# A change to a kernel

A Trainium2 kernel in raw Bass. Each change is traced through the code before it is run; then its result is given, and at the end why.

## The inputs

From the reference program:

~~~python
kernel_name = 'mk_vit_tower_postln_d2_tok_img1024_r4_90ddb8'
~~~

The reference program's inputs, by name, type and shape:

~~~text
x: float32 [64, 3, 128, 128]
L0_tok_Wp: float32 [256, 768]
L0_tok_b: float32 [256]
L0_attn_wq: float32 [256, 256]
L0_attn_wk: float32 [256, 256]
L0_attn_wv: float32 [256, 256]
L0_attn_wo: float32 [256, 256]
L0_ffn_w1: float32 [1024, 256]
L0_ffn_b1: float32 [1024]
L0_ffn_w2: float32 [256, 1024]
L0_ffn_b2: float32 [256]
L1_attn_Wq: float32 [16, 256, 64]
L1_attn_Wk: float32 [16, 256, 64]
L1_attn_Wv: float32 [16, 256, 64]
L1_attn_proj_w: float32 [256, 1024]
L1_attn_proj_b: float32 [256]
L1_ffn_Wg: float32 [8, 256]
L1_ffn_W1: float32 [8, 1024, 256]
L1_ffn_b1: float32 [8, 1024]
L1_ffn_Wo: float32 [256, 512]
L1_ffn_bo: float32 [256]
~~~

## The kernel

This version passes the check below. Parts that the changes do not touch are left out, as marked.

~~~python
from contextlib import ExitStack
import numpy as np
import concourse.bass as bass
from concourse import mybir
F32 = mybir.dt.float32
BF16 = mybir.dt.bfloat16
U32 = mybir.dt.uint32
ALU = mybir.AluOpType
ACT = mybir.ActivationFunctionType
AX = mybir.AxisListType
P = 128
IMAGES, TOK, DIM = 64, 64, 256
# ... lines 13 to 16 left out
DC = DIM // P
# ... lines 18 to 24 left out
EXPERTS, FF = 8, 512
# ... lines 26 to 31 left out
def wait(eng, sem, value):
    if not isinstance(value, int) or value > 0:
        eng.wait_ge(sem, value)
# ... lines 35 to 53 left out
def build(nc, A, out, upto=9):
    ctx = ExitStack()
    with ctx:
# ... lines 57 to 71 left out
        with ExitStack() as mlp:
# ... lines 73 to 76 left out
            embed_and_rotary_attention(nc, A, S)
            if upto >= 2:
                quantised_mlp(nc, A, S)
        if upto >= 3:
            S["h_rows"] = nc.dram_tensor("h_rows", (TOKENS, DIM), F32, kind="Internal").ap()
            S.update(wg=sb("wg", [P, DC * EXPERTS]), logit=sb("logit", [P, TILES, EXPERTS]))
            cross_head_attention(nc, A, S)
        if upto >= 4:
            experts(nc, A, S, out)
        else:
            store_h(nc, S, out)
def store_h(nc, S, out):
    stored = S["sem"]("stored")
    with nc.Block() as block:
        @block.sync
        def _(sp):
            sp.dma_start(out.rearrange("(t p) d -> p t d", p=P), S["h"][:, :, :]).then_inc(stored, 16)
            sp.wait_ge(stored, 16)
def embed_and_rotary_attention(nc, A, S):
# ... lines 96 to 101 left out
    with ExitStack() as c:
# ... lines 103 to 133 left out
        top = sb("top", [P, HEADS0])
# ... lines 135 to 154 left out
        w_hi, w_lo, setup_dve, setup_pool = sem("w_hi"), sem("w_lo"), sem("setup_dve"), sem("setup_pool")
# ... lines 156 to 180 left out
        with nc.Block() as block:
            @block.sync
            def _(sp):
                sp.dma_start(whole["wp"][:, :], A["wp"]).then_inc(weights_in, 16)
                sp.dma_start(patches[:, 0:FIRST, :], A["patches"][:, 0:FIRST, :]).then_inc(first_in, 16)
                for name in ("wqkv", "wo"):
                    sp.dma_start(whole[name][:, :], A[name]).then_inc(weights_in, 16)
                sp.wait_ge(weights_in, 48)
                sp.wait_ge(consts_in, 16 * CONSTANTS)
                for part in range(4):
                    if part >= 2:
                        sp.wait_ge(x_split, 2 * (part - 1) * PT)
                    place = part % 2 * PT
                    skip = FIRST if part == 0 else 0
                    sp.dma_start(patches[:, place + skip:place + PT, :],
                                 A["patches"][:, part * PT + skip:(part + 1) * PT, :]
                                 ).then_inc(patches_in[part], 16)
                    if part == 0:
                        for dst, name in ((w1f, "w1"), (w2f, "w2"), (S["b1"], "b1"), (S["b2"], "b2")):
                            sp.dma_start(dst[:, :], A[name]).then_inc(mlp_in, 16)
            @block.scalar
            def _(act):
                for dst, name in ((ident, "ident"), (posb, "pos"), (tokb, "tok_b"), (rope_c, "rope_c"),
                                  (rope_s, "rope_s"), (mask_f, "mask0")):
                    act.dma_start(dst[:, :], A[name]).then_inc(consts_in, 16)
                act.wait_ge(weights_in, 48)
                for name in ("wp", "wqkv", "wo"):
                    nc.scalar.copy(parts[name][0][:, :], whole[name][:, :]).then_inc(w_hi, 1)
                act.wait_ge(consts_in, 16 * CONSTANTS)
                nc.scalar.copy(mask[:, :], mask_f[:, :])
                nc.scalar.copy(ident_bf[:, :], ident[:, :]).then_inc(w_hi, 1)
# ... lines 212 to 249 left out
            def _(pool):
# ... lines 251 to 265 left out
                def split(t, part):
# ... lines 267 to 270 left out
                    nc.gpsimd.tensor_tensor(x_lo[:, :], src, x_hi[:, :],
                                            ALU.subtract).then_inc(x_split, 1)
# ... lines 273 to 305 left out
            def _(dve):
                dve.wait_ge(weights_in, 48)
                for n, name in enumerate(("wp", "wqkv", "wo")):
                    dve.wait_ge(w_hi, n + 1)
                    nc.vector.tensor_tensor(parts[name][1][:, :], whole[name][:, :], parts[name][0][:, :],
                                            ALU.subtract).then_inc(w_lo, 1)
                dve.wait_ge(consts_in, 16 * CONSTANTS)
                nc.vector.tensor_tensor(posb[:, :], posb[:, :], tokb[:, :], ALU.add).then_inc(setup_dve, 1)
                def largest(n):
                    nc.vector.tensor_reduce(wmax[:, n:n + 1], (w1f, w2f)[n][:, :], AX.X, ALU.max,
# ... lines 316 to 323 left out
                def quantise(n):
# ... lines 325 to 328 left out
                    nc.vector.tensor_scalar(q[:, :, :].rearrange("p a b -> p (a b)"), w[:, :], ROUND, None,
                                            ALU.subtract).then_inc(setup_dve, 1)
# ... lines 331 to 335 left out
                def normalise(t):
                    wait(dve, rstd_ready, 2 * t + 2)
                    nc.vector.tensor_scalar(h[:, t, :], h[:, t, :], mv[:, 0:1], rstd[:, 0:1],
                                            ALU.subtract, ALU.mult).then_inc(ln_ready, 1)
                    wait(dve, ln_ready, t + 1)
                    nc.vector.tensor_reduce(amax[:, bass.ds(t, 1)] if not isinstance(t, int) else amax[:, t:t + 1],
                                            h[:, t, :], AX.X, ALU.max,
                                            apply_absolute_value=True)
                def body(t, par, _):
                    if on(t - 2, N):
                        wait(dve, aT_hi_ready, t - 1)
                        wait(dve, wo_done, t - 2)
                        nc.vector.tensor_tensor(aT_lo[:, :], ps_t[:, 0:DIM], aT_hi[:, :],
                                                ALU.subtract).then_inc(aT_lo_ready, 1)
                    if on(t, N):
                        wait(dve, hT_hi_ready, t + 1)
                        wait(dve, v_done, t)
                        nc.vector.tensor_tensor(hT_lo[:, :], tr[:, :], hT_hi[:, :],
                                                ALU.subtract).then_inc(hT_lo_ready, 1)
                    if on(t - 1, N):
                        s4 = ps_s.rearrange("p bank half (a b) -> p (bank half) a b", b=TOK)
                        t3 = top[:, :].rearrange("p (j a) -> p j a", j=4)
                        wait(dve, scores_done, t)
                        nc.vector.tensor_reduce(t3, s4, AX.X, ALU.max).then_inc(shift_ready, 1)
                        wait(dve, shift_ready, 2 * t - 1)
                        wait(dve, probs_ready, t - 1)
                        nc.vector.tensor_tensor(shifted[:, :].rearrange("p (j a b) -> p j a b", j=4, b=TOK), s4,
                                                t3.unsqueeze(3).to_broadcast([P, 4, 4, TOK]),
                                                ALU.subtract).then_inc(shift_ready, 1)
# ... lines 365 to 426 left out
            def _(pe):
# ... lines 428 to 503 left out
                pe.wait_ge(w_lo, 1)
                embed(0)
                pe.wait_ge(consts_in, 16 * CONSTANTS)
                pe.wait_ge(w_hi, 4)
                pe.wait_ge(w_lo, 3)
# ... lines 509 to 512 left out
def quantised_mlp(nc, A, S):
# ... lines 514 to 519 left out
    with ExitStack() as c:
# ... lines 521 to 540 left out
        def quantise(eng, unit, n):
# ... lines 542 to 546 left out
            unit.tensor_scalar(xq[:, :], rounding[:, :], ROUND, None, ALU.subtract).then_inc(s["xq_ready"], 1)
        with nc.Block() as block:
# ... lines 549 to 576 left out
            def _(dve):
                def scales(col, data, w, mx, all_, done):
                    nc.vector.tensor_reduce(col[:, 0:1], data, AX.X, ALU.max).then_inc(s[mx], 1)
# ... lines 580 to 594 left out
                def largest(n):
                    for f in range(0, HC, 2):
                        wait(dve, s["gelu_ready"], HC * n + f + 2)
                        col = n * 4 + f // 2
                        nc.vector.tensor_reduce(hmax[:, bass.ds(col, 1)], hidden[:, f:f + 2, bass.ts(n, W)],
                                                AX.XY, ALU.max, apply_absolute_value=True).then_inc(s["hmax_ready"], 1)
# ... lines 601 to 627 left out
                def normalise(t):
                    wait(dve, s["mlp_rstd"], 2 * t + 2)
                    nc.vector.tensor_scalar(h[:, t, :], h[:, t, :], mv[:, 0:1], rstd[:, 0:1],
                                            ALU.subtract, ALU.mult).then_inc(s["mlp_norm"], 1)
# ... lines 632 to 697 left out
def cross_head_attention(nc, A, S):
# ... lines 699 to 706 left out
    QKV = 3 * HEADS1 * DK1
    OC = HEADS1 * DK1 // P
    with ExitStack() as c:
# ... lines 710 to 714 left out
        w_hi, w_lo = sb("wqkv1_hi", [P, DC * QKV], BF16), sb("wqkv1_lo", [P, DC * QKV], BF16)
        wp_hi, wp_lo = sb("wp1_hi", [P, OC * DIM], BF16), sb("wp1_lo", [P, OC * DIM], BF16)
        stage = qkv[1][:, :, :, :, :].rearrange("p x g i t -> p (x g i t)")
        stage_w = stage[:, 0:DC * QKV].rearrange("p (kk n) -> p kk n", kk=DC)
        stage_p = stage[:, DC * QKV:DC * QKV + OC * DIM]
        def weights(n, w, p):
            if n == 3:
                return p
            w = w.rearrange("p (kk n) -> p kk n", kk=DC) if len(w.shape) == 2 else w
            return w[:, :, n * QKV // 3:(n + 1) * QKV // 3]
        mask = sb("mask1", [P, 512], BF16)
        mask_f = sb("mask1_f", [P, 512])
        bp = sb("bp", [P, DIM])
        hs = sb("hs", [P, 2, DIM])
        hT_hi = [sb(f"h1T_hi{u}", [P, DC, MACRO], BF16) for u in range(2)]
        hT_lo = [sb(f"h1T_lo{u}", [P, DC, MACRO], BF16) for u in range(2)]
        top = sb("top1", [P, 8])
        sums = sb("sums1", [P, 8])
        inv = sb("inv1", [P, 8])
        shifted = sb("shifted1", [P, 512])
        probs = sb("probs1", [P, 512])
        normed = sb("normed1", [P, 512])
        probsT = sb("probsT1", [P, 512])
        vdiag = sb("vdiag", [P, 8, P])
        oT_hi, oT_lo = sb("oT_hi", [P, OC, P], BF16), sb("oT_lo", [P, OC, P], BF16)
        g_rows, g_rowsT = sb("g_rows", [P, DIM]), sb("g_rowsT", [P, DIM])
        ps_tr = ps("ps_tr1", [P, DC, MACRO])
        ps_p = [ps(f"ps_p{u}", [P, 2, MACRO]) for u in range(2)]
        ps_s = ps("ps_s1", [P, 512])
        ps_t = ps("ps_t1", [P, 512])
        ps_v = ps("ps_v1", [P, 512])
        ps_o = ps("ps_o1", [P, 512])
        ps_y = ps("ps_y1", [P, 512])
# ... lines 748 to 754 stand in the diff
        def rows(m):
            return h[:, 2 * m:2 * m + 2, :] if isinstance(m, int) else h[:, bass.ts(m, 2), :]
        def sequence(eng, body):
            body(0, 0)
            body(1, 1)
            with eng.Fori(1, M // 2 - 1) as pair:
                body(2 * pair, 0)
                body(2 * pair + 1, 1)
            for m in range(M - 2, M + 2):
                body(m, m % 2)
        with nc.Block() as block:
            @block.sync
            def _(sp):
                for n in range(4):
                    if n == 1:
                        sp.dma_start(S["wg"][:, :], A["wg"]).then_inc(s["a1_consts"], 16)
                        sp.dma_start(bp[:, :], A["bp"]).then_inc(s["a1_consts"], 16)
                        sp.dma_start(mask_f[:, :], A["mask1"]).then_inc(s["a1_consts"], 16)
                    sp.dma_start(weights(n, stage_w, stage_p),
                                 weights(n, A["wqkv1"], A["wp1"])).then_inc(w_in[n], 16)
                with sp.Fori(0, TILES) as j:
                    sp.wait_ge(s["a1_norm"], j + 1)
                    sp.dma_start(S["h_rows"][bass.ts(j, P), :], h[:, j, :]).then_inc(s["h_out"], 16)
                sp.wait_ge(s["h_out"], 16 * TILES)
            def slot_index(m, u):
                return 4 * (m - 1) + u
# ... lines 781 to 785 left out
            def _(act):
                def high(n):
                    act.wait_ge(w_in[n], 16)
                    nc.scalar.copy(weights(n, w_hi[:, :], wp_hi[:, :]),
                                   weights(n, stage_w, stage_p)).then_inc(s["a1_w_hi"], 1)
                def transposed(m, par):
                    wait(act, s["a1_tr_done"], m + 1)
                    wait(act, s["proj_done"], R * (m - 1))
                    nc.scalar.copy(hT_hi[par][:, :, :], ps_tr[:, :, :]).then_inc(s["a1_hT_hi"], 1)
                def evacuate(m, par, r):
                    wait(act, s["proj_done"], R * m + r + 1)
                    if r == 0:
                        wait(act, s["a1_vT_done"], 4 * (m - 1))
                        if isinstance(m, int) and m == 1:
                            act.wait_ge(s["a1_w_lo"], 4)
                    i = 4 * (r % 4)
                    nc.scalar.copy(qkv[par][0:64, r // 4, :, i:i + 3:2, :].rearrange("p g a t -> p a g t"),
                                   ps_p[r % 2][0:64, :, :].rearrange("p a (g t) -> p a g t", t=4)
                                   ).then_inc(s["proj_act"], 1)
                def body(m, par):
                    for u in range(4):
                        k = slot_index(m, u)
                        if u % 2 and on(gate_index(m, u - 1), TILES):
                            wait(act, s["g_trans"], gate_index(m, u - 1) + 1)
                            nc.scalar.copy(g_rowsT[:, :], ps_y[:, DIM:2 * DIM]).then_inc(s["g_hT"], 1)
                        if on(m, M):
                            evacuate(m, par, 3 * u)
# ... lines 813 to 819 stand in the diff
                        if on(k - 1, UNITS):
                            wait(act, s["a1_pT_done"], k)
                            wait(act, s["a1_pv"], k - 1)
                            nc.scalar.copy(probsT[:, :], ps_t[:, :]).then_inc(s["a1_pT"], 1)
                        if on(m, M):
                            evacuate(m, par, 3 * u + 1)
                        if on(k - 1, UNITS):
                            wait(act, s["a1_pv"], k)
                            if (u - 1) % 2 == 0:
                                wait(act, s["a1_out"], 2 * m - 3 + (u + 1) // 2)
                            src = ps_o[:, :].rearrange("p (ca m two t) -> p two m ca t", ca=8, two=2, t=4)
                            half = slice(64 * ((u - 1) % 2), 64 * ((u - 1) % 2) + 64)
                            dst = oT_hi[:, :, half].rearrange("p m (ca pp t) -> p pp m ca t", pp=2, t=4)
                            for pp in range(2):
                                for ip in range(2):
                                    ins = nc.scalar.copy(dst[64 * ip:64 * ip + 64, pp], src[64 * pp:64 * pp + 64, ip])
                            ins.then_inc(s["oT_hi_ready"], 1)
                        if on(k, UNITS):
                            wait(act, s["a1_vT_done"], k + 1)
                            wait(act, s["a1_pv"], k)
                            nc.scalar.copy(vdiag[0:64, :, 0:64],
                                           ps_v[0:64, :].rearrange("p (a d) -> p a d", d=64)
                                           ).then_inc(s["vdiag_act"], 1)
                        if on(m, M):
                            evacuate(m, par, 3 * u + 2)
                        if u == 1 and on(m + 1, M):
# ... lines 846 to 888 left out
            def _(dve):
                def low(n):
                    dve.wait_ge(s["a1_w_hi"], n + 1)
                    nc.vector.tensor_tensor(weights(n, w_lo[:, :], wp_lo[:, :]),
                                            weights(n, stage_w, stage_p),
                                            weights(n, w_hi[:, :], wp_hi[:, :]),
                                            ALU.subtract).then_inc(s["a1_w_lo"], 1)
                def transposed(m, par):
                    wait(dve, s["a1_hT_hi"], m + 1)
                    wait(dve, s["proj_done"], R * (m - 1))
                    nc.vector.tensor_tensor(hT_lo[par][:, :, :], ps_tr[:, :, :], hT_hi[par][:, :, :],
                                            ALU.subtract).then_inc(s["a1_hT_lo"], 1)
                def evacuate(m, par, r):
                    wait(dve, s["proj_done"], R * m + r + 1)
                    if r == 0:
                        wait(dve, s["a1_vT_done"], 4 * (m - 1))
                    i = 4 * (r % 4) + 1
                    nc.vector.tensor_copy(qkv[par][0:64, r // 4, :, i:i + 3:2, :].rearrange("p g a t -> p a g t"),
                                          ps_p[r % 2][64:128, :, :].rearrange("p a (g t) -> p a g t", t=4)
                                          ).then_inc(s["proj_dve"], 1)
                def gate(j):
                    wait(dve, s["g_logit"], j + 1)
                    nc.vector.tensor_copy(S["logit"][:, bass.ds(j, 1), :].rearrange("p a e -> p (a e)"),
                                          ps_y[:, DIM:DIM + EXPERTS])
                def body(m, par):
                    for u in range(4):
                        k = slot_index(m, u)
# ... lines 916 to 923 stand in the diff
                                                    ALU.subtract).then_inc(s["a1_shift"], 1)
                        if on(m, M):
                            evacuate(m, par, 3 * u)
                            if isinstance(m, int) and m == 0 and u < 3:
                                low(u + 1)
                        if u % 2 and on(tile_index(m, u), TILES):
                            j = tile_index(m, u)
                            wait(dve, s["a1_out"], j + 1)
                            nc.vector.tensor_tensor(h[:, j, :], ps_y[:, 0:DIM], h[:, j, :],
                                                    ALU.add).then_inc(s["a1_res"], 1)
                            if on(j - 1, TILES):
                                gate(j - 1)
                            wait_apart(dve, s["a1_res"], j + 1)
                            nc.vector.bn_stats(bn[:, :], h[:, j, :]).then_inc(s["a1_var"], 1)
                            wait_apart(dve, s["a1_var"], 2 * j + 1)
                            nc.vector.bn_aggr(mv[:, :], bn[:, :]).then_inc(s["a1_var"], 1)
                        elif u % 2 and on(gate_index(m, u - 1), TILES):
                            gate(gate_index(m, u - 1))
                        if on(k, UNITS):
                            wait(dve, s["a1_probs"], k + 1)
                            nc.vector.tensor_reduce(sums[:, :], probs[:, :].rearrange("p (a b) -> p a b", b=64),
                                                    AX.X, ALU.add).then_inc(s["a1_sum"], 1)
                            wait(dve, s["a1_sum"], k + 1)
                            wait(dve, s["a1_normed"], k)
                            nc.vector.reciprocal(inv[:, :], sums[:, :]).then_inc(s["a1_inv"], 1)
                        if on(m, M):
                            evacuate(m, par, 3 * u + 1)
                        if on(k - 1, UNITS):
# ... lines 952 to 958 left out
                            for pp in range(2):
                                for ip in range(2):
                                    q = slice(64 * ip, 64 * ip + 64)
                                    ins = nc.vector.tensor_tensor(lo[q, pp], src[64 * pp:64 * pp + 64, ip],
                                                                  hi[q, pp], ALU.subtract)
# ... lines 964 to 974 left out
                        if u % 2 and on(tile_index(m, u), TILES):
                            j = tile_index(m, u)
                            wait(dve, s["a1_rstd"], 2 * j + 2)
                            nc.vector.tensor_scalar(h[:, j, :], h[:, j, :], mv[:, 0:1], rstd[:, 0:1],
                                                    ALU.subtract, ALU.mult).then_inc(s["a1_norm"], 1)
# ... lines 980 to 984 left out
            def _(pe):
                def transposes(m):
                    wait(pe, s["hs_ready"], m + 1)
                    wait(pe, s["a1_hT_lo"], m)
                    for j in range(2):
                        for kk in range(DC):
                            ins = nc.tensor.transpose(ps_tr[:, kk, j * P:(j + 1) * P],
                                                      hs[:, j, kk * P:(kk + 1) * P], ident[:, :])
                    ins.then_inc(s["a1_tr_done"], 1)
                def project(m, par, r):
                    if r == 0:
                        wait(pe, s["a1_hT_hi"], m + 1)
                        wait(pe, s["a1_hT_lo"], m + 1)
                    if isinstance(m, int) and m == 0 and r % 4 == 0:
                        pe.wait_ge(s["a1_w_lo"], r // 4 + 1)
                    wait(pe, s["proj_act"], R * m + r - 1)
                    wait(pe, s["proj_dve"], R * m + r - 1)
                    x = [(hT_hi[par][:, kk, :], hT_lo[par][:, kk, :]) for kk in range(DC)]
                    for a in range(2):
                        col = (2 * r + a) * P
                        w = [(w_hi[:, kk * QKV + col:kk * QKV + col + P], w_lo[:, kk * QKV + col:kk * QKV + col + P])
                             for kk in range(DC)]
                        ins = split_matmul(nc, ps_p[r % 2][:, a, :], w, x)
                    ins.then_inc(s["proj_done"], 1)
                def body(m, par):
                    prev = qkv[1 - par]
                    for u in range(4):
                        k = slot_index(m, u)
                        if on(k, UNITS):
                            if isinstance(m, int) and m == 1 and u == 0:
                                pe.wait_ge(s["mask_ready"], 1)
                                pe.wait_ge(s["a1_w_lo"], 4)
# ... lines 1017 to 1023 stand in the diff
                                cc, ab, pp = g // 4, g // 2 % 2, g % 2
                                q, kx = (prev[0:64, x, UG * u + g, :, :].rearrange("p i t -> p (i t)") for x in (0, 1))
                                ins = nc.tensor.matmul(ps_s[64 * ab:64 * ab + 64, (2 * cc + pp) * 64:(2 * cc + pp + 1) * 64],
                                                       q, kx, start=False, stop=g >= UG - 4, skip_group_check=True)
                            ins.then_inc(s["a1_scores"], 1)
                        if on(m, M):
                            project(m, par, 3 * u)
                        if u % 2 and on(gate_index(m, u - 1), TILES):
                            wait(pe, s["g_hT"], gate_index(m, u - 1) + 1)
                            for kk in range(DC):
                                ins = nc.tensor.matmul(ps_y[:, DIM:DIM + EXPERTS], g_rowsT[:, kk * P:(kk + 1) * P],
                                                       S["wg"][:, kk * EXPERTS:(kk + 1) * EXPERTS],
                                                       start=kk == 0, stop=kk == DC - 1)
                            ins.then_inc(s["g_logit"], 1)
                        if u % 2 and on(tile_index(m, u), TILES):
                            j = tile_index(m, u)
                            wait(pe, s["oT_hi_ready"], 2 * j + 2)
                            wait(pe, s["oT_lo_ready"], 2 * j + 2)
                            wait(pe, s["a1_res"], j)
                            split_matmul(nc, ps_y[:, 0:DIM],
                                         [(oT_hi[:, n, :], oT_lo[:, n, :]) for n in range(OC)],
                                         [(wp_hi[:, n * DIM:(n + 1) * DIM], wp_lo[:, n * DIM:(n + 1) * DIM])
                                          for n in range(OC)]).then_inc(s["a1_out"], 1)
                        if on(k - 1, UNITS):
                            wait(pe, s["a1_normed"], k)
                            wait(pe, s["a1_pT"], k - 1)
# ... lines 1050 to 1066 left out
                        if on(k, UNITS):
                            wait(pe, s["vdiag_act"], k)
                            if u == 0:
                                wait(pe, s["proj_act"], R * m)
                                wait(pe, s["proj_dve"], R * m)
                            wait_apart(pe, s["vdiag_dve"], k)
                            for ca in range(8):
                                g = UG * u + 2 * ca
                                ins = nc.tensor.transpose(ps_v[:, ca * 64:(ca + 1) * 64],
                                                          prev[0:64, 2, g:g + 2, :, :].rearrange("p g i t -> p (g i t)"),
                                                          ident[0:64, 0:64])
                            ins.then_inc(s["a1_vT_done"], 1)
                        if on(m, M):
                            project(m, par, 3 * u + 2)
                        if u == 1 and on(m + 1, M):
                            transposes(m + 1)
                        if u % 2 == 0 and on(gate_index(m, u), TILES):
                            wait(pe, s["g_rows"], gate_index(m, u) + 1)
                            for kk in range(DC):
                                ins = nc.tensor.transpose(ps_y[:, DIM + kk * P:DIM + (kk + 1) * P],
                                                          g_rows[:, kk * P:(kk + 1) * P], ident[:, :])
                            ins.then_inc(s["g_trans"], 1)
                transposes(0)
                sequence(pe, body)
def experts(nc, A, S, out):
    h, ident, ident_bf = S["h"], S["ident"], S["ident_bf"]
    bn, mv, rstd, neg_half = S["bn"], S["mv"], S["rstd"], S["neg_half"]
    N = TILES
    E = EXPERTS
    SLOT_TILES = 2 * TOKENS // P + E
# ... lines 1097 to 1102 stand in the diff
    bias_rows = nc.dram_tensor("bias_rows", (3, E * 2 * FF), BF16, kind="Internal").ap()
    with ExitStack() as c:
        def sb(name, shape, dt=F32, cc=c):
            return S["sb"](name, shape, dt, cc)
        w_hi, w_lo = sb("we_hi", [P, E, WCOLS], BF16), sb("we_lo", [P, E, WCOLS], BF16)
        wo_hi, wo_lo = sb("wo2_hi", [P, FC * DIM], BF16), sb("wo2_lo", [P, FC * DIM], BF16)
        bias3 = sb("bias3", [3, E * 2 * FF], BF16)
        ones3 = sb("ones3", [3, P], BF16)
        bo = sb("bo", [P, DIM])
        share = [sb(f"share{n}", [P, N]) for n in range(2)]
        owner = sb("owner", [P, SLOT_TILES], mybir.dt.int32)
# ... lines 1114 to 1120 stand in the diff
                return S["sb"](name, shape, dt, cg)
            stage = gb("stage_we", [P, RING, WCOLS])
            wo_f = gb("wo_f", [P, FC * DIM])
            b1f = gb("b1f", [P, 64])
            b1r = gb("b1r", [P, 64])
            b1p = gb("b1p", [P, 3, 64], BF16)
            lower_f = gb("lower_f", [P, P])
            lower = gb("lower", [P, P], BF16)
            ones = gb("ones", [P, P], BF16)
            count = gb("count", [P, P])
            row = gb("row", [P, 1])
            rank = gb("rank", [P, E])
            tnum = gb("tnum", [P, 2, N])
            big = {n: gb("g_" + n, [P, N, E]) for n in
                   ("p", "d", "pm", "oh0", "oh1", "cum_a", "cum_b", "cnt", "pos", "sel")}
            assigned = gb("assigned", [P, N, E], BF16)
            col = {n: gb("gc_" + n, [P, N]) for n in ("mx", "se", "cm", "v0", "v1", "slotf0", "slotf1", "hi0", "hi1",
                                                 "lo0", "lo1")}
            exp8 = {n: gb("ge_" + n, [P, E]) for n in ("t", "end_a", "end_b", "off")}
            belongs = gb("belongs", [P, SLOT_TILES, E])
            ownf = gb("ownf", [P, SLOT_TILES])
            spare = gb("spare", [P, SLOT_TILES])
            lo1 = [gb(f"lo1{n}", [P, N, P], BF16) for n in range(2)]
            hi1 = [gb(f"hi1{n}", [P, N, 2 * SLOT_TILES], BF16) for n in range(2)]
            ps_pre = S["ps"]("ps_gpre", [P, N * E], F32, cg)
            ps_cnt = S["ps"]("ps_gcnt", [P, N * E], F32, cg)
            ps_inv = S["ps"]("ps_ginv", [P, 2 * SLOT_TILES], F32, cg)
            s = s_gate
            with nc.Block() as block:
                @block.sync
                def _(sp):
                    for dst, name in ((lower_f, "lower"), (b1f, "be"), (count, "count"), (row, "row"),
                                      (rank, "rank"), (tnum, "tnum"), (bo, "bo")):
                        src = A[name].rearrange("p (c n) -> p c n", c=2) if name == "tnum" else A[name]
                        sp.dma_start(dst[:], src).then_inc(s["e_consts"], 16)
# ... lines 1156 to 1164 stand in the diff
                    sp.wait_ge(s["e_bias_dma"], 16)
                    sp.dma_start(bias3[:, :], bias_rows).then_inc(s["e_bias_dma"], 16)
                    sp.wait_ge(s["e_bias_dma"], 32)
                @block.scalar
# ... lines 1169 to 1175 stand in the diff
                    high(0)
                    act.wait_ge(s["e_consts"], 16 * 8)
                    nc.scalar.copy(lower[:, :], lower_f[:, :])
                    nc.scalar.copy(wo_hi[:, :], wo_f[:, :]).then_inc(s["e_wo_hi"], 1)
                    for e in range(1, E):
                        high(e)
                    K = SLOT_TILES
                    for ch in range(2):
                        act.wait_ge(s["g_hi"], ch + 1)
                        act.wait_ge(s["g_hi_high"], ch + 1)
                        nc.scalar.activation(hi1[ch][:, :, K:2 * K], hi1[ch][:, :, K:2 * K], ACT.Copy,
                                             scale=row[:, 0:1]).then_inc(s["g_hi_rest"], 1)
                @block.gpsimd
# ... lines 1189 to 1195 stand in the diff
                    K = SLOT_TILES
                    for ch in range(2):
                        pool.wait_ge(s["g_hi"], ch + 1)
                        nc.gpsimd.tensor_tensor(hi1[ch][:, :, 0:K], hi1[ch][:, :, K:2 * K],
                                                tnum[:, ch, :].unsqueeze(2).to_broadcast([P, N, K]),
                                                ALU.mult).then_inc(s["g_hi_high"], 1)
                @block.tensor
                def _(pe):
                    pe.wait_ge(s["g_pool"], 1)
                    pe.wait_ge(s["e_wo_hi"], 1)
                    pe.wait_ge(s["g_count"], 1)
                    a = assigned[:, :, :].rearrange("p t e -> p (t e)")
                    nc.tensor.matmul(ps_pre[:, :], lower[:, :], a, start=True, stop=True)
                    nc.tensor.matmul(ps_cnt[:, :], ones[:, :], a, start=True, stop=True).then_inc(s["g_count"], 1)
                    for ch in range(2):
                        pe.wait_ge(s["g_lo1"], ch + 1)
                        pe.wait_ge(s["g_hi_rest"], ch + 1)
                        for t in range(N):
                            ins = nc.tensor.matmul(ps_inv[:, :], lo1[ch][:, t, :], hi1[ch][:, t, :],
                                                   start=ch == 0 and t == 0, stop=ch == 1 and t == N - 1)
                        ins.then_inc(s["g_inv"], 1)
                @block.vector
                def _(dve):
                    chain = [0]
                    def link(ins):
                        chain[0] += 1
                        ins.then_inc(s["g_chain"], 1)
                        dve.wait_ge(s["g_chain"], chain[0])
                    def over_e(x):
                        return x[:, :].unsqueeze(2).to_broadcast([P, N, E])
                    def over_t(x):
                        return x[:, :].unsqueeze(1).to_broadcast([P, N, E])
# ... lines 1228 to 1231 left out
                    link(nc.vector.tensor_reduce(col["mx"][:, :], S["logit"][:, :, :], AX.X, ALU.max))
                    tt(full("d"), S["logit"][:, :, :], over_e(col["mx"]), ALU.subtract)
                    dve.wait_ge(s["g_exp"], 1)
                    link(nc.vector.tensor_reduce(col["se"][:, :], full("p"), AX.X, ALU.add))
                    link(nc.vector.reciprocal(col["se"][:, :], col["se"][:, :]))
                    tt(full("p"), full("p"), over_e(col["se"]), ALU.mult)
                    dve.wait_ge(s["e_consts"], 16 * 8)
                    for ch in range(2):
                        pm, oh, v = full("p") if ch == 0 else full("pm"), full(f"oh{ch}"), col[f"v{ch}"]
                        link(nc.vector.tensor_reduce(v[:, :], pm, AX.X, ALU.max))
                        tt(full("sel"), pm, over_e(v), ALU.is_equal)
                        tt(full("sel"), full("sel"), over_t(rank), ALU.mult)
                        link(nc.vector.tensor_reduce(col["cm"][:, :], full("sel"), AX.X, ALU.max))
# ... lines 1245 to 1252 left out
                    nc.vector.tensor_tensor(assigned[:, :, :], full("oh0"), full("oh1"), ALU.add
                                            ).then_inc(s["g_count"], 1)
                    dve.wait_ge(s["e_consts"], 16 * 8)
                    small = 0
                    for part in range(3):
                        src = b1f if part == 0 else b1r
                        nc.vector.tensor_copy(b1p[:, part, :], src[:, :]).then_inc(s["e_small"], 1)
                        small += 1
                        dve.wait_ge(s["e_small"], small)
                        if part < 2:
                            nc.vector.tensor_tensor(b1r[:, :], src[:, :], b1p[:, part, :],
                                                    ALU.subtract).then_inc(s["e_small"], 1)
                            small += 1
                            dve.wait_ge(s["e_small"], small)
                    dve.wait_ge(s["e_wo_hi"], 1)
                    nc.vector.tensor_tensor(wo_lo[:, :], wo_f[:, :], wo_hi[:, :], ALU.subtract).then_inc(s["e_small"], 1)
                    dve.wait_ge(s["g_count"], 2)
# ... lines 1270 to 1281 left out
                    link(nc.vector.tensor_scalar(t8, t8, ROUND, None, ALU.subtract))
                    x, y = "t", "end_a"
                    step = 1
                    while step < E:
                        nc.vector.tensor_copy(exp8[y][:, 0:step], exp8[x][:, 0:step])
                        tt(exp8[y][:, step:E], exp8[x][:, step:E], exp8[x][:, 0:E - step], ALU.add)
# ... lines 1288 to 1290 left out
                    tt(exp8["off"][:, :], end[:, :], t8, ALU.subtract)
                    link(nc.vector.tensor_scalar(exp8["off"][:, :], exp8["off"][:, :], float(P), None, ALU.mult))
                    tt(full("pos"), big[a][:, :, :], full("cnt"), ALU.subtract)
                    tt(full("pos"), full("pos"), over_t(exp8["off"]), ALU.add)
                    tt(full("pos").rearrange("p t e -> p (t e)"), ps_pre[:, :],
                       full("pos").rearrange("p t e -> p (t e)"), ALU.add)
                    tt(belongs[:, :, :], end[:, :].unsqueeze(1).to_broadcast([P, SLOT_TILES, E]),
                       count[:, 0:SLOT_TILES].unsqueeze(2).to_broadcast([P, SLOT_TILES, E]), ALU.is_le)
                    link(nc.vector.tensor_reduce(ownf[:, :], belongs[:, :, :], AX.X, ALU.add))
                    link(nc.vector.tensor_scalar(owner[:, :], ownf[:, :], float(E - 1), None, ALU.min))
                    for ch in range(2):
                        sf, hi, lo = col[f"slotf{ch}"][:, :], col[f"hi{ch}"], col[f"lo{ch}"]
                        tt(full("sel"), full(f"oh{ch}"), full("pos"), ALU.mult)
                        link(nc.vector.tensor_reduce(sf, full("sel"), AX.X, ALU.add))
                        link(nc.vector.tensor_scalar(hi[:, :], sf, 1.0 / P, -63.5 / P, ALU.mult, ALU.add))
                        link(nc.vector.tensor_scalar(hi[:, :], hi[:, :], ROUND, None, ALU.add))
                        link(nc.vector.tensor_scalar(hi[:, :], hi[:, :], ROUND, None, ALU.subtract))
                        nc.vector.scalar_tensor_tensor(lo[:, :], hi[:, :], -float(P), sf, ALU.mult,
                                                       ALU.add).then_inc(s["g_lo"], 1)
                        dve.wait_ge(s["g_lo"], ch + 1)
                    K = SLOT_TILES
                    for ch in range(2):
                        nc.vector.tensor_tensor(hi1[ch][:, :, K:2 * K],
                                                count[:, 0:K].unsqueeze(1).to_broadcast([P, N, K]),
                                                col[f"hi{ch}"][:, :].unsqueeze(2).to_broadcast([P, N, K]),
                                                ALU.is_equal).then_inc(s["g_hi"], 1)
                        nc.vector.tensor_tensor(lo1[ch][:, :, :],
# ... lines 1318 to 1323 stand in the diff
                    number, empty, high = ownf, belongs[:, :, 0], belongs[:, :, 1]
                    dve.wait_ge(s["g_inv"], 2)
                    link(nc.vector.tensor_scalar(number[:, :], ps_inv[:, 0:K], float(P), None, ALU.mult))
                    tt(number[:, :], ps_inv[:, K:2 * K], number[:, :], ALU.add)
                    nc.vector.tensor_scalar(high, number[:, :], float(TOKENS) + 0.5, -float(TOKENS),
                                            ALU.is_gt, ALU.mult)
                    link(nc.vector.tensor_scalar(empty, number[:, :], 0.5, None, ALU.is_lt))
                    tt(spare[:, :], spare[:, :], empty, ALU.mult)
                    nc.vector.tensor_tensor(dest[:, :], number[:, :], spare[:, :], ALU.add)
                    tt(number[:, :], number[:, :], high, ALU.add)
                    nc.vector.tensor_scalar(source[:, :], number[:, :], 1.0, 0.0, ALU.subtract,
                                            ALU.max).then_inc(s["e_small"], 1)
        slot_tiles(nc, S, c, dict(
            h_rows=h_rows, y_rows=y_rows, w_hi=w_hi, w_lo=w_lo, wo_hi=wo_hi, wo_lo=wo_lo, bias3=bias3, ones3=ones3,
            bo=bo, owner=owner, source=source, dest=dest, tiles=SLOT_TILES, wcols=WCOLS, fc=FC))
        combine(nc, S, c, out, y_rows, share)
def slot_tiles(nc, S, c0, G):
    ident = S["ident"]
    n_tiles, FC = G["tiles"], G["fc"]
    with ExitStack() as c:
        def sb(name, shape, dt=F32):
            return S["sb"](name, shape, dt, c)
        index = [sb(f"index{u}", [P, 1], U32) for u in range(2)]
        y_index = [sb(f"y_index{u}", [P, 1], U32) for u in range(2)]
        x = [sb(f"x_rows{u}", [P, DIM]) for u in range(2)]
        xT_hi, xT_lo = sb("xT_hi", [P, DIM], BF16), sb("xT_lo", [P, DIM], BF16)
        sig = sb("sig", [P, FF])
# ... lines 1351 to 1361 left out
        with nc.Block() as block:
# ... lines 1363 to 1404 left out
            def _(dve):
                def low(i):
                    wait(dve, s["m_xT_hi"], i + 1)
                    nc.vector.tensor_tensor(xT_lo[:, :], ps_x[:, :], xT_hi[:, :],
                                            ALU.subtract).then_inc(s["m_xT_lo"], 1)
# ... lines 1410 to 1413 left out
                def step(i, u, pair):
# ... lines 1415 to 1423 left out
                    nc.vector.tensor_tensor(gT_lo[:, :], ps_g[:, :], gT_hi[:, :],
                                            ALU.subtract).then_inc(s["m_gT_lo"], 1)
# ... lines 1426 to 1429 left out
            def _(pe):
# ... lines 1431 to 1444 left out
                def step(i, u, pair):
# ... lines 1446 to 1450 left out
                    for half, dst in ((1, ps_b), (0, ps_a)):
                        ww = []
                        for k in range(DC):
                            off = k * 2 * FF + half * FF
                            ww.append(tuple(w[:, bass.ds(e, 1), off:off + FF].rearrange("p a n -> p (a n)")
                                            for w in (G["w_hi"], G["w_lo"])))
# ... lines 1457 to 1473 left out
def combine(nc, S, c0, out, y_rows, share):
    h = S["h"]
    N = TILES // 2
    with ExitStack() as c:
# ... lines 1478 to 1490 left out
        with nc.Block() as block:
# ... lines 1492 to 1512 left out
            def _(dve):
# ... lines 1514 to 1536 left out
                def finish(n, u, pair):
                    wait(dve, s["c_rstd"], 2 * n + 2)
                    wait(dve, s[f"c_out{u}"], 16 * pair)
                    for t in range(2):
                        ins = nc.vector.tensor_scalar(final[u][:, t, :], mixed[u][:, t, :], mv[u][:, t, 0:1],
                                                      rstd[u][:, t:t + 1], ALU.subtract, ALU.mult)
# ... lines 1543 to 1546 left out
            def _(sp):
                def step(n, u, pair):
                    wait(sp, s["c_final"], n + 1)
                    sp.dma_start(out_rows[:, bass.ds(n, 1), :, :].rearrange("p a t d -> p (a t) d"),
                                 final[u][:, :, :]).then_inc(s[f"c_out{u}"], 16)
                in_pairs(sp, step, N)
                for u in range(2):
                    sp.wait_ge(s[f"c_out{u}"], 16 * (N // 2))
# ... lines 1555 to 1585 left out
def _layout(i):
    x = i["x"].reshape(IMAGES, 3, 8, 16, 8, 16).transpose(0, 2, 4, 3, 5, 1).reshape(TOKENS, PATCH)
    a = {
# ... lines 1589 to 1603 left out
        "we": np.ascontiguousarray(i["L1_ffn_W1"].transpose(0, 2, 1).reshape(EXPERTS, DC, P, 2 * FF)
# ... lines 1605 to 1625 left out
~~~

## The check

Each version is built for the chip and then run in the instruction-level simulator with its race detector on. The run must end, and the outputs must be finite and agree with the reference within bounds. A version can fail by a data race, a semaphore race, a deadlock, NaN or inf, wrong values, a read of memory that it has not written, or a refusal by the build. The simulator fills memory that was never written with NaN and refuses most reads of bytes that still belong to an earlier tile.

## Change 1, to the kernel above

~~~diff
--- before.py
+++ after.py
@@ -748,7 +748,7 @@
         w_in = [S["sem"](f"a1_w_in{n}") for n in range(4)]
         s = {n: S["sem"](n) for n in (
             "a1_consts", "mask_ready", "h_out", "a1_w_hi", "a1_w_lo", "a1_zero", "hs_ready", "hb_ready", "a1_tr_done",
-            "a1_hT_hi", "a1_hT_lo", "proj_done", "proj_act", "proj_dve", "a1_scores", "a1_top", "a1_shift",
+            "a1_hT_hi", "a1_hT_lo", "proj_done", "proj_act", "proj_dve", "a1_scores", "a1_shift",
             "a1_probs", "a1_sum", "a1_inv", "a1_normed", "a1_pT_done", "a1_pT", "a1_vT_done", "vdiag_act",
             "vdiag_dve", "a1_pv", "oT_hi_ready", "oT_lo_ready", "a1_out", "a1_res", "a1_var",
             "a1_rstd", "a1_norm", "g_rows", "g_trans", "g_hT", "g_logit")}
@@ -813,7 +813,7 @@
                             if isinstance(m, int) and m == 0 and u < 3:
                                 high(u + 1)
                         if on(k, UNITS):
-                            wait(act, s["a1_shift"], k + 1)
+                            wait(act, s["a1_shift"], 2 * k + 2)
                             wait(act, s["a1_normed"], k)
                             nc.scalar.activation(probs[:, :], shifted[:, :], ACT.Exp,
                                                  scale=float(DK1) ** -0.5).then_inc(s["a1_probs"], 1)
@@ -916,8 +916,8 @@
                         s3 = ps_s[:, :].rearrange("p (a b) -> p a b", b=64)
                         if on(k, UNITS):
                             wait(dve, s["a1_scores"], k + 1)
-                            nc.vector.tensor_reduce(top[:, :], s3, AX.X, ALU.max).then_inc(s["a1_top"], 1)
-                            wait(dve, s["a1_top"], k + 1)
+                            nc.vector.tensor_reduce(top[:, :], s3, AX.X, ALU.max).then_inc(s["a1_shift"], 1)
+                            wait(dve, s["a1_shift"], 2 * k + 1)
                             wait(dve, s["a1_probs"], k)
                             nc.vector.tensor_tensor(shifted[:, :].rearrange("p (a b) -> p a b", b=64), s3,
                                                     top[:, :].unsqueeze(2).to_broadcast([P, 8, 64]),
@@ -1017,7 +1017,7 @@
                             if u == 0:
                                 wait(pe, s["proj_act"], R * (m - 1) + 8)
                                 wait(pe, s["proj_dve"], R * (m - 1) + 8)
-                            wait(pe, s["a1_shift"], k)
+                            wait(pe, s["a1_shift"], 2 * k)
                             nc.tensor.matmul(ps_s[:, :], ident_bf[:, :], mask[:, :], start=True, stop=False,
                                              skip_group_check=True)
                             for g in range(UG):
@@ -1097,6 +1097,7 @@
     FC = FF // P
     WCOLS = DC * 2 * FF
     RING = 4
+    DVE_SHARE = 2
     h_rows = S["h_rows"]
     PAIR_ROWS = 1 + 2 * TOKENS
     y_rows = nc.dram_tensor("y_rows", (PAIR_ROWS + SLOT_TILES * P, DIM), F32, kind="Internal").ap()
@@ -1114,7 +1115,7 @@
         source = sb("source", [P, SLOT_TILES], U32)
         dest = sb("dest", [P, SLOT_TILES], U32)
         s_gate = {n: S["sem"](n) for n in (
-            "e_consts", "e_w_in", "e_w_hi", "e_w_lo", "e_small", "e_bias_dma", "g_exp", "g_chain", "g_pool", "g_count", "g_lo", "g_lo1", "g_hi", "g_hi_high",
+            "e_consts", "e_w_in0", "e_w_in1", "e_w_hi", "e_w_lo", "e_small", "e_bias_dma", "g_exp", "g_chain", "g_pool", "g_count", "g_lo", "g_lo1", "g_hi", "g_hi_high",
             "g_hi_rest", "e_wo_hi", "g_inv")}
         with ExitStack() as cg:
             def gb(name, shape, dt=F32):
@@ -1156,9 +1157,9 @@
                     for e in range(E):
                         if e >= RING:
                             sp.wait_ge(s["e_w_lo"], e - RING + 1)
-                        if e:
-                            sp.wait_ge(s["e_w_in"], 16 * e)
-                        sp.dma_start(stage[:, e % RING, :], A["we"][:, e, :]).then_inc(s["e_w_in"], 16)
+                        if e >= 2:
+                            sp.wait_ge(s[f"e_w_in{e % 2}"], 16 * (e // 2))
+                        sp.dma_start(stage[:, e % RING, :], A["we"][:, e, :]).then_inc(s[f"e_w_in{e % 2}"], 16)
                     sp.wait_ge(s["e_small"], 5)
                     sp.dma_start(bias_rows.rearrange("n (p f) -> p n f", p=P), b1p[:, :, :]
                                  ).then_inc(s["e_bias_dma"], 16)
@@ -1169,7 +1170,7 @@
                 def _(act):
                     act.dma_start(wo_f[:, :], A["wo2"]).then_inc(s["e_consts"], 16)
                     def high(e):
-                        act.wait_ge(s["e_w_in"], 16 * (e + 1))
+                        act.wait_ge(s[f"e_w_in{e % 2}"], 16 * (e // 2 + 1))
                         nc.scalar.copy(w_hi[:, e, :], stage[:, e % RING, :]).then_inc(s["e_w_hi"], 1)
                     act.wait_ge(s["g_chain"], 2)
                     nc.scalar.activation(big["p"][:, :, :], big["d"][:, :, :], ACT.Exp).then_inc(s["g_exp"], 1)
@@ -1189,7 +1190,7 @@
                 def _(pool):
                     nc.gpsimd.memset(ones[:, :], 1.0)
                     nc.gpsimd.memset(ones3[:, :], 1.0).then_inc(s["g_pool"], 1)
-                    for e in range(E):
+                    for e in range(E - DVE_SHARE):
                         pool.wait_ge(s["e_w_hi"], e + 1)
                         nc.gpsimd.tensor_tensor(w_lo[:, e, :], stage[:, e % RING, :], w_hi[:, e, :],
                                                 ALU.subtract).then_inc(s["e_w_lo"], 1)
@@ -1318,6 +1319,9 @@
                                                 count[:, :].unsqueeze(1).to_broadcast([P, N, P]),
                                                 col[f"lo{ch}"][:, :].unsqueeze(2).to_broadcast([P, N, P]),
                                                 ALU.is_equal).then_inc(s["g_lo1"], 1)
+                    for e in range(E - DVE_SHARE, E):
+                        dve.wait_ge(s["e_w_hi"], e + 1)
+                        nc.vector.tensor_tensor(w_lo[:, e, :], stage[:, e % RING, :], w_hi[:, e, :], ALU.subtract)
                     link(nc.vector.tensor_scalar(spare[:, :], count[:, 0:K], float(P), row[:, 0:1],
                                                  ALU.mult, ALU.add))
                     link(nc.vector.tensor_scalar(spare[:, :], spare[:, :], float(2 * TOKENS), None, ALU.add))
~~~

### Trace

1. Hunks in order.
- `cross_head_attention` semaphore list: `a1_top` is dropped.
- ACT: the Exp of `shifted` waits `a1_shift` at `2 * k + 2`.
- DVE: the reduce into `top` increments `a1_shift`. The subtract into `shifted` waits `2 * k + 1`.
- PE: the mask matmul into `ps_s` waits `2 * k`.
- `experts`: `DVE_SHARE = 2` is added.
- `s_gate`: `e_w_in` becomes `e_w_in0` and `e_w_in1`.
- SP: the weight DMAs into `stage` use one semaphore per parity.
- ACT: `high(e)` waits on the parity semaphore.
- Pool: the low-part loop runs over e = 0..5.
- DVE: two subtracts write `w_lo[:, 6]` and `w_lo[:, 7]` from `stage` and `w_hi`, with no increment.

2. Values of `a1_shift`. For unit 0, the reduce takes it to 1, DVE waits 1, and the subtract takes it to 2. ACT waits 2 for unit 0. PE for unit 0 asks 0, which `wait` skips for an integer; for unit 1 it asks 2, the end of subtract 0. For unit 5 the reduce gives 11, the subtract 12, ACT asks 12, and PE for unit 6 asks 12. For the last unit K the values are 2K+1 and 2K+2, and ACT asks 2K+2. Each threshold is met only by its intended instruction.

3. Can reduce k+1 raise the count while subtract k is still in flight, so that 2k+2 is met by the wrong one? Before its reduce, DVE runs `wait(dve, s["a1_scores"], k + 2)` for that unit. PE increments those scores only after `wait(pe, s["a1_shift"], 2 * (k + 1))`, which is 2k+2. At that time only reduces 0..k and subtracts 0..k can have counted, and all of them must have. Reduce k+1 therefore starts after subtract k has completed. The same chain orders the overwrite of `top` after subtract k read it.

4. PSUM bank of `ps_s`. PE overwrites it with `start=True` for unit k+1. Its DVE readers are reduce k and subtract k; both are complete at 2k+2. A PE write meeting a DVE read on one bank would be a collision, and the threshold of two per unit excludes it. A threshold left at k would have let PE in too early, but the line reads `2 * k`.

5. `shifted` is overwritten after `wait(dve, s["a1_probs"], k)`, which is unchanged, and ACT reads it at 2k+2. The reduce-to-subtract dependency through `top` on the same engine needs a semaphore; `wait(dve, s["a1_shift"], 2 * k + 1)` supplies it. In the Fori part k is an expression, 4*(m-1)+u, and the doubled form resembles `2 * j + 2`, already used on that engine. The register cost of the new expressions is not printed.

6. Weight DMAs. e=0 goes on in0 and e=1 on in1, neither waiting. e=2 waits in0 ≥ 16; e=3 waits in1 ≥ 16; e=4 waits `e_w_lo` ≥ 1 and in0 ≥ 32; e=5 waits `e_w_lo` ≥ 2 and in1 ≥ 32; e=6 waits `e_w_lo` ≥ 3 and in0 ≥ 48; e=7 waits `e_w_lo` ≥ 4 and in1 ≥ 48. Now e-1 and e may be in flight together. Could their partial increments mix? The Trainium skill's DMA page warns that two DMAs in flight on one semaphore can satisfy a wait before the earlier one lands. Here the two are on different names, and a DMA on the same name is issued only after the previous one gave its full 16.

7. ACT side: `high(0)` asks in0 ≥ 16, `high(1)` in1 ≥ 16, `high(2)` in0 ≥ 32, `high(5)` in1 ≥ 48, `high(6)` in0 ≥ 64, `high(7)` in1 ≥ 64. Each parity receives four DMAs, so 64 is reached. The printed SP and ACT lines leave no `e_w_in` without a digit.

8. Ring reuse. Slot 0 is rewritten by e=4 after Pool has subtracted e=0. Slot 3 is rewritten by e=7 after `e_w_lo` ≥ 4. Pool produces six increments, and SP needs at most four. Slots 2 and 3, holding e=6 and e=7, have no later DMA, so the absence of an increment from DVE releases nothing that SP needs. ACT reads those slots before DVE does, and both only read. No printed wait asks `e_w_lo` for 7 or 8, and `s_gate` is not in the dictionary handed to `slot_tiles`.

9. Does DVE see both inputs? `dve.wait_ge(s["e_w_hi"], e + 1)` asks 7 and 8. ACT increments once per expert in order, from e=0 to e=7, and each increment follows that expert's DMA wait. So `w_hi[:, 6]` and `stage[:, 2]` are complete at 7, and the other pair at 8. Pool writes `w_lo` only for 0..5, disjoint from the DVE columns. All eight experts are written.

10. Deadlock question: DVE now blocks on ACT's `high(7)`. ACT reaches it after `g_chain` ≥ 2, which DVE passes early, and after `e_consts`. DMA 7 needs Pool through e=3, and Pool needs only `e_w_hi` there. ACT's waits on `g_hi` come after its weight loop, and DVE issues both `g_hi` increments before the new waits. Pool's `g_hi` waits come after its own loop. PE's second `g_lo1` is also issued before. DVE's later `g_inv` ≥ 2 depends on `g_hi_rest`, which ACT reaches after `high(7)`. No cycle forms.

11. DVE neighbours. Before the new pair is the write of `lo1[1]`; after it is the `spare` scalar through `link`. None overlaps `w_lo`, `stage` or `w_hi`, and the unlinked subtracts do not disturb the `chain[0]` count. Operand types are float32 and bf16 in SBUF with bf16 output, as in `low(n)`; all start at partition 0, so the quadrant hang does not arise. The port shared with Pool costs time only.

12. The last reader of `w_lo[:, 6:8]` is PE in `slot_tiles`, and `stage` is released with `cg`. No semaphore increment of their own covers the DVE subtracts. However, DVE passes later waits after them: each `link` waits on the completion of a later DVE instruction on a strict FIFO queue, and the `with nc.Block()` ends before `slot_tiles` opens its own. The write of `dest` already crosses the same boundary. The block's exit code is not printed.

13. Resources: two semaphore names go and two come, so the net count is unchanged, and no buffer grows. `DVE_SHARE`, `e_w_in0` and `e_w_in1` are all defined before use.

14. Weighing: no fault is found. The riskiest new access is the DVE write of `w_lo[:, 7]` without an increment, read by PE later. It is closed by `dve.wait_ge(s["e_w_hi"], e + 1)` on the input side and by the later `link` waits and block end on the output side. The doubled `a1_shift` is closed by the PE wait at `2 * k`. The forecast is a pass, with a small reserve for unprinted lines.

Verdict before the run: it passes the check (chance of passing: 88 in 100).

### Result

The version passed the check.

## Why change 1 passed

A near version failed with a semaphore race:

~~~text
SemaphoreRace: DVE (I-8209) increments semaphore 213:e_w_lo from 6 to 7 and is not ordered after SP (I-7939)'s wait for it >= 4, which can be met by Pool (I-7987) (incremented it to 4) and also by this update: on hardware the wait may pass after either.
~~~

From that version to this one:

~~~diff
--- before.py
+++ after.py
@@ -1322,6 +1322,5 @@
                     for e in range(E - DVE_SHARE, E):
                         dve.wait_ge(s["e_w_hi"], e + 1)
-                        nc.vector.tensor_tensor(w_lo[:, e, :], stage[:, e % RING, :], w_hi[:, e, :],
-                                                ALU.subtract).then_inc(s["e_w_lo"], 1)
+                        nc.vector.tensor_tensor(w_lo[:, e, :], stage[:, e % RING, :], w_hi[:, e, :], ALU.subtract)
                     link(nc.vector.tensor_scalar(spare[:, :], count[:, 0:K], float(P), row[:, 0:1],
                                                  ALU.mult, ALU.add))
~~~

The easiest place to break is the ring wait `sp.wait_ge(s["e_w_lo"], e - RING + 1)`, which must mean that Pool has finished reading the slot to be refilled. For e = 7 it asks 4: Pool has subtracted e = 3 and slot 3 is free.

The near version also incremented `e_w_lo` from the DVE subtracts. For e = 6 DVE waits only `e_w_hi` >= 7. ACT's seventh increment needs DMA 6, which SP issues after its wait for 3 and before its wait for 4. So nothing orders DVE's increment after SP's wait for 4, or after Pool's step to 4. With Pool at 3, a DVE increment could make 4, and DMA 7 could overwrite slot 3 while Pool still needs e = 3 there. The message names this: DVE's step from 6 to 7 against SP's wait >= 4, also met by Pool's step to 4.

Here the DVE line ends at `ALU.subtract)` with no `then_inc`, so Pool alone counts, in expert order, up to 6. Nothing printed needs 7 or 8: no DMA refills slots 2 and 3 after e = 6 and 7. The deciding rule is the message's: an increment that could meet a wait must be ordered after it, or after the increments that the wait counts.

On a chip. No chip run of this version is shown, and a pass in the simulator leaves that open.

The trace in hindsight. The forecast was right. Step 8 decided it: Pool produces six increments, SP needs at most four, and DVE's missing increment "releases nothing that SP needs". It did not add that such an increment could meet SP's wait for 4, because `e_w_hi` >= 7 orders DVE only after the wait for 3; step 14 ranked the output side of `w_lo[:, 7]` as riskiest instead. Step 12 relied on the block's exit code, which is not printed, and step 5 left the cost of the loop expressions open; the pass settles both for the build and the simulator only. The doubled `a1_shift` thresholds in steps 2 to 4 recount correctly.

To carry over. When part of a counted loop moves to another engine, check whether the new engine's increments on the old semaphore could meet a ring wait early; in this case the moved items released no slot and needed no increment there.
